# A change to a kernel

A Trainium2 kernel in raw Bass. Each change is traced through the code before it is run; then its result is given, and at the end why.

## The inputs

The reference program's inputs, by name, type and shape:

~~~text
L0_attn_x: float32 [4, 512, 128]
L0_attn_ln_g: float32 [128]
L0_attn_ln_b: float32 [128]
L0_attn_mh_g: float32 [8, 64]
L0_attn_mh_b: float32 [8, 64]
L0_attn_W_up_l: float32 [256, 128]
L0_attn_b_up_l: float32 [256]
L0_attn_W_up_r: float32 [512, 128]
L0_attn_b_up_r: float32 [512]
L0_attn_W_down: float32 [128, 512]
L0_attn_b_down: float32 [128]
L0_attn_conv_w: float32 [4]
L0_attn_conv_b: float32 []
L0_attn_W_skip: float32 [512, 256]
L0_attn_b_skip: float32 [512]
L0_attn_W_i: float32 [8, 256]
L0_attn_b_i: float32 [8]
L0_attn_W_f: float32 [8, 256]
L0_attn_b_f: float32 [8]
L0_attn_W_o: float32 [512, 256]
L0_attn_b_o: float32 [512]
L0_attn_W_q: float32 [512, 256]
L0_attn_b_q: float32 [512]
L0_attn_W_k: float32 [512, 256]
L0_attn_b_k: float32 [512]
L0_attn_W_v: float32 [512, 256]
L0_attn_b_v: float32 [512]
L0_ffn_w_router: float32 [128, 8]
L0_ffn_w1: float32 [8, 128, 512]
L0_ffn_b1: float32 [8, 512]
L0_ffn_w2: float32 [8, 512, 128]
L0_ffn_b2: float32 [8, 128]
~~~

## The kernel

This version passes the check below. Parts that the changes do not touch are left out, as marked.

~~~python
import math
from contextlib import ExitStack
import concourse.bass as bass
from concourse import mybir
F32 = mybir.dt.float32
F32R = mybir.dt.float32r
BF16 = mybir.dt.bfloat16
I32 = mybir.dt.int32
U32 = mybir.dt.uint32
ALU = mybir.AluOpType
ACT = mybir.ActivationFunctionType
AX_X = mybir.AxisListType.X
P = 128
D = 128
NT = 16
NB = 4
NC = 4
S = NC * P
NE = 8
F = 512
FC = F // P
NBLK = NT + NE - 1
W1C = F + FC
SLOT = D + 1
RING = 4
H = 8
HD = 64
HID = H * HD
# ... lines 29 to 34 stand in the diff
               ("thr", 16), ("blk", 24), ("reset16", 128), ("sel", 1024), ("decl", 128), ("decr", 4), ("reset", 512)):
    CONST[_n] = (_at, _w)
    _at += _w
NCONST = _at
FIRST, KEPT = CONST["mask"][0], CONST["sel"][0]
Q = P // NC
COPIES = Q // 8
COL = {"g": 0, "b": 1, "bshift": 2, "bul": 10, "bq": 12, "bk": 16, "bif": 20}
NCOL = 21
BROW = {"bv": 0, "bo": 512, "br": 1024, "bsk": 1536}
ROW = {"mhb": 0, "mhg": 512, "bdown": 1024, "cw": 1152, "cb": 1156}
NBROW, NROW = 2048, 1157
class Steps:
    def __init__(self, eng, sem):
        self.eng, self.sem, self.base, self.n = eng, sem, 0, 0
    def did(self, ins):
        ins.then_inc(self.sem, 1)
        self.n += 1
    def do(self, ins):
        self.did(ins)
        self.eng.wait_ge(self.sem, self.base + self.n)
    def settle(self):
        self.eng.wait_ge(self.sem, self.base + self.n)
    def loop(self, i, per):
        self.before = self.base + self.n
        self.base, self.n, self.per = self.before + i * per, 0, per
    def looped(self, count):
        assert self.n == self.per, (self.n, self.per)
        self.base, self.n = self.before + count * self.per, 0
def macaron(nc, x, consts, colpack, rowpack, w_router, w1, w2, b2, wul, wult, wurt, wqt, wkt, wskt, wvt, wot,
            wift, wdt, out):
    x_v = x.rearrange("(t p) d -> p t d", p=P)
    out_v = out.rearrange("(t p) d -> p t d", p=P)
    slots = [nc.dram_tensor(f"slots_{f}", [NBLK * P, SLOT], F32, kind="Internal").ap() for f in range(2)]
    by_token = [nc.dram_tensor(f"by_token_{f}", [NT * P + NBLK * P, D], F32, kind="Internal").ap() for f in range(2)]
    with ExitStack() as ctx:
        def sb(name, shape, dt=F32):
            return ctx.enter_context(nc.sbuf_tensor(name, shape, dt))
        def sem(name):
            return ctx.enter_context(nc.semaphore(name))
        bank = [ctx.enter_context(nc.psum_tensor(f"bank{i}", [P, 512], F32)) for i in range(8)]
        with ExitStack() as first:
            def whole(name, shape):
                return first.enter_context(nc.sbuf_tensor(name, shape, F32))
            W2 = whole("W2", [P, NE, FC, D])
            BROWS = whole("BROWS", [P, 4 * HID])
            WQT, WKT, WSKT = (whole(name, [P, 2, HID]) for name in ("WQT", "WKT", "WSKT"))
            whole("UNDER_WVL", [P, 2 * HID])
            WURT = whole("WURT", [P, HID])
            WCT = whole("WCT", [P, 256])
            whole("UNDER_XTL", [P, 512])
            XC = whole("XC", [P, 2, 512])
        with ExitStack() as second:
            second.enter_context(nc.sbuf_tensor("BEFORE_XN1", [P, NE * FC * D + 4 * HID], F32))
            XN1 = second.enter_context(nc.sbuf_tensor("XN1", [P, NT, SLOT], F32))
        WQH, WKH, WSKH = (sb(name, [P, 2, HID], F32R) for name in ("WQH", "WKH", "WSKH"))
# ... lines 91 to 96 left out
        X = sb("X", [P, NT, D])
# ... lines 98 to 113 left out
        IDB = sb("IDB", [P, P], BF16)
        MASKB = sb("MASKB", [P, 512], BF16)
# ... lines 116 to 129 left out
        XN0 = sb("XN0", [P, NT, SLOT])
        XN = [XN0, XN1]
        XNT = sb("XNT", [P, 4, 512])
        ST = sb("ST", [P, NT, 6])
        LNA = sb("LNA", [P, 8, NT])
        EX = sb("EX", [P, NT, NE])
        OH = sb("OH", [P, NT, NE])
        RT = sb("RT", [P, 8, NT])
        TOTE = sb("TOTE", [P, NE, NT])
        INCL = sb("INCL", [P, NE, NT])
        RK = sb("RK", [P, NT, NE])
        CMP = sb("CMP", [P, NE, NT])
# ... lines 142 to 145 left out
        POS = sb("POS", [P, NT], U32)
        MHALF = sb("MHALF", [P, NT])
# ... lines 148 to 164 left out
        F15 = sb("F15", [P, P])
        FL = sb("FL", [P, 2, P])
        AG = sb("AG", [P, 2, P])
        MM = sb("MM", [P, P])
        REST = sb("REST", [P, P])
        MHI, MMID = sb("MHI", [P, P], BF16), sb("MMID", [P, P], BF16)
        M3 = sb("M3", [P, P], BF16)
        ENDS, CARRY = sb("ENDS", [P, 2, NC]), sb("CARRY", [P, 2, NC])
        MIN, MINC = sb("MIN", [P, NC + 1]), sb("MINC", [P, NC])
        PAIR = sb("PAIR", [P, 2])
        GM = sb("GM", [P, 2, NC * NP_])
        IO = sb("IO", [P, 192])
        WHERE = sb("WHERE", [P, 16])
        SELR, DECLQ, HEADS = (sb(name, [P, P]) for name in ("SELR", "DECLQ", "HEADS"))
        CMASK, ROWM, PICK = sb("CMASK", [P, NC]), sb("ROWM", [P, NC * NP_]), sb("PICK", [P, NC, H])
        NMU, BIF = sb("NMU", [P, 2]), sb("BIF", [P, 2])
        AC = sb("AC", [P, NC, H])
        EW = sb("EW", [P, NC, H])
        DEC = sb("DEC", [P, NC, NP_])
        MINB = sb("MINB", [P, NC, NP_])
        E1 = sb("E1", [P, NP_, P])
        QS = sb("QS", [P, NP_, P])
        KW = sb("KW", [P, 2, H, HD])
        VX = sb("VX", [P, 2, H, HD + 1])
        RTH = sb("RTH", [P, HID])
        xn_flat = XN0[:, :, :].rearrange("p t w -> p (t w)")
        OT = xn_flat[:, 0:2 * HID].rearrange("p (i n) -> p i n", i=2)
        GR23 = sb("GR23", [P, 2, HID])
        GR = [xn_flat[:, 2 * HID:3 * HID], xn_flat[:, 3 * HID:4 * HID], GR23[:, 0, :], GR23[:, 1, :]]
        SK = [HT[:, i, :, :].rearrange("p c t -> p (c t)") for i in range(2)] + [SK23[:, i, :] for i in range(2)]
        DT = WVT[:, :, :].rearrange("p i (m t) -> p i m t", t=P)
        PT = WOT[:, :, :].rearrange("p i (m t) -> p i m t", t=P)
        w1r_flat = W1R[:, :, :].rearrange("p i n -> p (i n)")
        H2 = w1r_flat[:, 0:HID].rearrange("p (h d) -> p h d", h=H)
        SQ = w1r_flat[:, HID:2 * HID].rearrange("p (h d) -> p h d", h=H)
        CS = sb("CS", [P, NP_, HD + 1])
        DN = sb("DN", [P, 2, 2, NP_])
        HS = sb("HS", [P, 4, H])
        OUT = sb("OUT", [P, HID])
        B2R = OUT[:, :].rearrange("p (j d) -> p j d", j=RING)
        OUTT = sb("OUTT", [P, FC, P])
        CREDIT = sb("CREDIT", [1, 13])
        x_loaded = [sem(f"x_loaded_{q}") for q in range(4)]
        first_loaded, consts_loaded, cols_loaded = sem("first_loaded"), sem("consts_loaded"), sem("cols_loaded")
        ffn_loaded, attn_loaded = sem("ffn_loaded"), sem("attn_loaded")
        cleared, constants_cast = sem("cleared"), sem("constants_cast")
        counted, picks_ready = sem("counted"), sem("picks_ready")
        bif_scaled, bif_full, carry_ready = sem("bif_scaled"), sem("bif_full"), sem("carry_ready")
        fill_made, out_stored = sem("fill_made"), sem("out_stored")
        slots_filled = [sem(f"slots_filled_{f}") for f in range(2)]
        dve_step, pool_step = sem("dve_step"), sem("pool_step")
        def per_ffn(name):
            return [sem(f"{name}_{f}") for f in range(2)]
        def per_ffn_ring(name, n=RING):
            return [[sem(f"{name}_{f}_{i}") for i in range(n)] for f in range(2)]
# ... lines 220 to 226 stand in the diff
        h_full, relu_act, relu_dve = per_ffn("h_full"), per_ffn("relu_act"), per_ffn("relu_dve")
        y_full, y_ready, y_sent = per_ffn("y_full"), per_ffn("y_ready"), per_ffn_ring("y_sent")
        y_loaded, ffn_done = per_ffn_ring("y_loaded"), per_ffn("ffn_done")
        folds_ready, fold_full, folds_split = sem("folds_ready"), sem("fold_full"), sem("folds_split")
        skip_bias_ready = sem("skip_bias_ready")
        attn_consts = sem("attn_consts")
        w2_loaded, w_high, w_low = sem("w2_loaded"), sem("w_high"), sem("w_low")
        xt_high, xc_high, xc_low = sem("xt_high"), sem("xc_high"), sem("xc_low")
        a_var, a_rstd, z_ready, u_ready = sem("a_var"), sem("a_rstd"), sem("z_ready"), sem("u_ready")
        ubd_ready = sem("ubd_ready")
        pj_full, pj_free = sem("pj_full"), [sem(f"pj_free_{i}") for i in range(2)]
        tr_full, tr_free = sem("tr_full"), sem("tr_free")
        tanh_ready, xc_ready, rows_ready = sem("tanh_ready"), sem("xc_ready"), sem("rows_ready")
        rth_ready, m3_ready = sem("rth_ready"), sem("m3_ready")
        dm_full, dm_free, st_full, pt_ready = sem("dm_full"), sem("dm_free"), sem("st_full"), sem("pt_ready")
        hv_full, hv_read, cs_ready, qs_ready = sem("hv_full"), sem("hv_read"), sem("cs_ready"), sem("qs_ready")
        cen_ready, sq_ready, hvar_ready = sem("cen_ready"), sem("sq_ready"), sem("hvar_ready")
        hn_ready, outg_ready = sem("hn_ready"), sem("outg_ready")
        PJ = bank[0:2]
        TR, DM = bank[2], bank[3]
        SB = bank[4:6]
        NB_ = bank[6:8]
        PJ_USES = ["z", "x0", "x1", "v0", "o0", "gates", "r0", "q0", "q1", "q2", "q3", "k0", "k1", "k2", "k3", "s0",
                   *(f"{what}{c}" for c in range(1, NC) for what in "vors")]
        NPJ = len(PJ_USES)
        TR_USES = ["k0", "k1", "u0", "k2", "u1", "o0", "d0", "k3", "u2", "o1", "d1", "o2", "d2", "o3", "d3"]
        NTR = len(TR_USES)
        def pj_bank(use):
            return PJ_USES.index(use) % 2
        def pj_full_at(b, use):
            return pj_full, b * NPJ + PJ_USES.index(use) + 1
        def pj_read_at(b, use):
            return pj_free[pj_bank(use)], b * (NPJ // 2) + PJ_USES.index(use) // 2 + 2
        DM_USES = ["carry", "columns", *(f"{what}{c}" for c in range(NC) for what in ("even", "odd", "state"))]
        NDM = len(DM_USES)
        def dm_full_at(b, use):
            return dm_full, b * NDM + DM_USES.index(use) + 1
        def dm_read_at(b, use):
            return dm_free, b * NDM + DM_USES.index(use) + 2
        def tr_at(b, use):
            return b * NTR + TR_USES.index(use) + 1
        def tr_read_at(b, use):
            return tr_free, tr_at(b, use) + 1
        def tr_full_at(b, use):
            return tr_full, tr_at(b, use)
        block = ctx.enter_context(nc.Block())
        def over_blocks(eng, turn):
            for j in range(RING):
                turn(j, j, 0)
            with eng.Fori(1, NBLK // RING) as n:
                for j in range(RING):
                    turn(RING * n + j, j, n)
            for j in range(NBLK % RING):
                turn(NBLK // RING * RING + j, j, NBLK // RING)
        GROUPS = [[(0, NT // 2), (NT // 2, NT)], [(0, NT - 4), (NT - 4, NT)]]
        TAIL = NBLK // RING * RING
        @block.sync
        def _(sp):
            for q in range(4):
                sp.dma_start(X[:, 4 * q:4 * q + 4, :], x_v[:, 4 * q:4 * q + 4, :]).then_inc(x_loaded[q], 16)
            sp.dma_start(K[:, FIRST:], consts[:, FIRST:KEPT]).then_inc(consts_loaded, 16)
            sp.dma_start(COLS[:, :], colpack).then_inc(cols_loaded, 16)
            sp.dma_start(BROWS[:, :], rowpack[0:NBROW].partition_broadcast(P)).then_inc(cols_loaded, 16)
            sp.dma_start(ROWS[:, :], rowpack[NBROW:NBROW + NROW].partition_broadcast(P)).then_inc(cols_loaded, 16)
            sp.wait_ge(fill_made, 1)
            sp.dma_start(slots[0].rearrange("(k p) w -> p k w", p=P), FILL).then_inc(slots_filled[0], 16)
            sp.dma_start(W1[:, :, :], w1).then_inc(ffn_loaded, 16)
            sp.dma_start(W2[:, :, :, :], w2).then_inc(ffn_loaded, 16)
            sp.dma_start(B2[:, :, :], b2.partition_broadcast(P)).then_inc(ffn_loaded, 16)
            sp.dma_start(slots[1].rearrange("(k p) w -> p k w", p=P), FILL).then_inc(slots_filled[1], 16)
            for f in range(2):
                if f == 1:
                    sp.wait_ge(pj_full, NB * NPJ)
                    sp.dma_start(W2[:, :, :, :], w2).then_inc(w2_loaded, 16)
                def load_block(k, j):
                    sp.dma_start(XB[:, j, :], slots[f][bass.ds(k * P, P), :]).then_inc(xb_loaded[f][j], 16)
                def turn(k, j, n):
                    if isinstance(k, int) and k + RING >= NBLK:
                        return
# ... lines 306 to 312 stand in the diff
                    for j in range(RING):
                        turn(RING * n + j, j, n)
                for k in range(TAIL - RING, NBLK):
                    turn(k, k % RING, k // RING)
                for j in range(RING):
                    sp.wait_ge(y_sent[f][j], 16 * len(range(j, NBLK, RING)))
                if f == 0:
                    sp.wait_ge(slots_filled[1], 16)
                for q in range(4):
                    sp.dma_start(YG[:, 4 * q:4 * q + 4, :], by_token[f][512 * q:512 * (q + 1), :]
                                 .rearrange("(t p) d -> p t d", p=P)).then_inc(y_loaded[f][q], 16)
            for g in range(4):
                sp.wait_ge(ffn_done[1], 4 * g + 4)
                sp.dma_start(out_v[:, 4 * g:4 * g + 4, :], X[:, 4 * g:4 * g + 4, :]).then_inc(out_stored, 16)
            sp.wait_ge(out_stored, 64)
        @block.gpsimd
        def _(pool):
            g = nc.gpsimd
            step = Steps(pool, pool_step)
            step.did(g.memset(MHALF[:, :], -0.5))
            def count(at, pattern, base, per_partition):
                n = math.prod(num for _, num in pattern)
                return g.iota(IO[:, at:at + n], pattern, base=base, channel_multiplier=per_partition,
                              allow_small_or_imprecise_dtypes=True)
            step.did(count(0, [[0, 1]], 0, 1))
            step.did(count(1, [[-Q, 3]], -Q, 1))
            step.did(count(4, [[8, 3]], 8, 0))
            step.did(count(8, [[2, 4]], 0, 0))
            step.did(count(16, [[0, 4], [1, Q]], 0, 0))
            step.settle()
            count(144, [[1, NC], [0, H]], 0, 0).then_inc(counted, 1)
            step.did(g.memset(FILL, 0.0))
            step.settle()
            def rstd(f, group):
                lo, hi = GROUPS[f][group]
                pool.wait_ge(var_ready[f], group + 1)
                g.tensor_tensor(LNA[:, 5, lo:hi], LNA[:, 4, lo:hi], MHALF[:, lo:hi], ALU.pow).then_inc(rstd_ready[f], 1)
            def token_numbers(f):
                step.do(g.tensor_copy(XN[f][:, :, D], const("token")))
            def ffn(f):
                if f == 0:
                    rstd(0, 0)
                rstd(f, 1)
                if f == 0:
                    pool.wait_ge(consts_loaded, 16)
                    g.tensor_copy(FILL[:, :, D], const("fill")).then_inc(fill_made, 1)
                    g.memset(ZB[:, :, :], 1.0)
                    g.memset(VX[:, :, :, :], 1.0).then_inc(cleared, 1)
                token_numbers(f)
                pool.wait_ge(slots_filled[f], 16)
# ... lines 363 to 369 stand in the diff
                    g.indirect_dma_start(out=by_token[f],
                                         out_offset=bass.IndirectOffsetOnAxis(ap=IDX[:, j:j + 1], axis=0),
                                         in_=YB[:, j, :], in_offset=None).then_inc(y_sent[f][j], 16)
            def norms(b):
                pool.wait_ge(a_var, b + 1)
                g.tensor_tensor(LA[:, 6:8, :], LA[:, 4:6, :], MHALF[:, 0:8].rearrange("p (i j) -> p i j", i=2),
                                ALU.pow).then_inc(a_rstd, 1)
            def add_bdown(b):
                pool.wait_ge(u_ready, b + 1)
                g.tensor_tensor(UB[:, :, :], UB[:, :, :],
                                row("bdown", D).unsqueeze(1).to_broadcast([P, 4, D]), ALU.add).then_inc(ubd_ready, 1)
            def head_norm(b, c):
                n = b * NC + c
                pool.wait_ge(hvar_ready, n + 1)
                step.do(g.tensor_tensor(HS[:, 3, :], HS[:, 2, :], MHALF[:, 0:H], ALU.pow))
                step.do(g.tensor_tensor(H2[:, :, :], H2[:, :, :],
                                        HS[:, 3, :].unsqueeze(2).to_broadcast([P, H, HD]), ALU.mult))
                step.do(g.tensor_tensor(H2[:, :, :], H2[:, :, :],
                                        row("mhg", HID).rearrange("p (h d) -> p h d", h=H), ALU.mult))
                pool.wait_ge(*pj_read_at(b, f"s{c}"))
                g.tensor_tensor(H2[:, :, :].rearrange("p h d -> p (h d)"), H2[:, :, :].rearrange("p h d -> p (h d)"),
                                SK[c], ALU.add).then_inc(hn_ready, 1)
            def sequence(b, last):
                head_norm(b, 0)
                if not last:
                    norms(b + 1)
                if last:
                    rstd(1, 0)
                head_norm(b, 1)
                if not last:
                    add_bdown(b + 1)
                head_norm(b, 2)
                head_norm(b, 3)
            ffn(0)
            pool.wait_ge(cols_loaded, 48)
            norms(0)
            add_bdown(0)
            with pool.Fori(0, NB - 1) as b:
                step.loop(b, 3 * NC)
                sequence(b, False)
            step.looped(NB - 1)
            sequence(NB - 1, True)
            ffn(1)
        @block.scalar
        def _(act):
            a = nc.scalar
            act.dma_start(K[:, 0:FIRST], consts[:, 0:FIRST]).then_inc(first_loaded, 16)
            act.dma_start(WR[:, :], w_router).then_inc(first_loaded, 16)
            for dst, src in ((WULT[:, :], wult), (WURT[:, :], wurt), (WQT[:, :, :], wqt),
                             (WKT[:, :, :], wkt), (WSKT[:, :, :], wskt), (WVT[:, :, :], wvt), (WOT[:, :, :], wot),
                             (WIFT[:, :, :], wift), (WDT[:, :, :], wdt)):
                act.dma_start(dst, src).then_inc(attn_loaded, 16)
            def xn_channels(f, q):
                act.wait_ge(xt_full[f], q + 1)
                a.activation(XNT[:, q, :], bank[q % 2][:, :], ACT.Copy).then_inc(xt_copied[f], 1)
            def ffn(f):
# ... lines 426 to 429 left out
                if f == 0:
                    act.wait_ge(consts_loaded, 16)
                    a.activation(IDB[:, :], ident, ACT.Copy)
                    a.activation(MASKB[:, :], const("mask"), ACT.Copy)
# ... lines 434 to 438 left out
                    a.activation(WCH[:, :], bank[5][:, 0:256], ACT.Copy).then_inc(w_high, 1)
                    act.wait_ge(fold_full, 4)
                    act.wait_ge(skip_bias_ready, 1)
                    for high, i in ((WURH, 6), (WVH, 7), (WOH, 4)):
                        a.activation(high[:, :], bank[i][:, :], ACT.Copy).then_inc(w_high, 1)
                def x_block(k, j):
                    act.wait_ge(xbt_full[f], k + 1)
                    a.activation(XBT[:, j % 2, :], bank[j % 2][:, 0:P], ACT.Copy).then_inc(xbt_copied[f], 1)
                def relu(k, j):
                    act.wait_ge(h_full[f], 2 * k + 1)
                    for c in range(2):
                        ins = a.activation(HT[:, j % 2, c, :], bank[2 + j % 2][:, c * P:(c + 1) * P], ACT.Relu,
# ... lines 451 to 567 left out
                if not last:
                    head_qk(b + 1, 3)
                out_t(b, 2)
                if not last:
                    for m in range(4, 8):
                        head_qk(b + 1, m)
                    take(b + 1, 0, "s")
                    head_columns(b + 1)
                    decays(b + 1, 0, 0)
                out_t(b, 3)
            def split_weights():
                act.wait_ge(y_full[0], NBLK)
                act.wait_ge(attn_consts, 1)
                for high, weights in ((WQH, WQT), (WKH, WKT), (WSKH, WSKT)):
                    a.activation(high[:, :, :], weights[:, :, :], ACT.Copy).then_inc(w_high, 1)
            ffn(0)
            split_weights()
            head_in(0)
            head_silu(0)
            take(0, 0, "v")
            take(0, 0, "o")
            round_xc(0)
            head_gates(0)
            take(0, 0, "r")
            for m in range(8):
                head_qk(0, m)
            take(0, 0, "s")
            head_columns(0)
            decays(0, 0, 0)
            with act.Fori(0, NB - 1) as b:
                sequence(b, False)
            sequence(NB - 1, True)
            ffn(1)
        @block.tensor
        def _(pe):
            t_ = nc.tensor
            def mm(o, l, r, start=True, stop=True):
                return t_.matmul(o, l, r, start=start, stop=stop, skip_group_check=True)
            def mm3(o, l, r, start=True, stop=True):
                mm(o, l[0], r[0], start, False)
                mm(o, l[0], r[1], False, False)
                return mm(o, l[1], r[0], False, stop)
            def xn_channels(f, q):
                pe.wait_ge(xn_ready[f], 4 * q + 4)
                if q >= 2:
                    pe.wait_ge(xt_copied[f], q - 1)
                elif f == 1:
                    pe.wait_ge(*pj_read_at(NB - 1, PJ_USES[NPJ - 2 + q]))
                for j in range(4):
                    ins = t_.transpose(bank[q % 2][:, j * P:(j + 1) * P], XN[f][:, 4 * q + j, 0:D], ident)
                ins.then_inc(xt_full[f], 1)
            def logits(f, q):
                pe.wait_ge(xt_copied[f], q + 1)
                if f == 1:
                    pe.wait_ge(*dm_read_at(NB - 1, DM_USES[-1]))
# ... lines 623 to 628 stand in the diff
                for q in range(3 * f, 4):
                    xn_channels(f, q)
                    if q > 3 * f:
                        logits(f, q - 1)
                logits(f, 3)
                pe.wait_ge(onehot_ready[f], 1)
                oh = OH[:, :, :].rearrange("p t e -> p (t e)")
                mm(bank[2][:, 0:P], const("tri"), oh)
                mm(bank[2][:, P:2 * P], const("ones"), oh).then_inc(ranks_full[f], 1)
                if f == 0:
                    pe.wait_ge(attn_loaded, 144)
                    pe.wait_ge(folds_ready, 1)
                    for j in range(2):
                        ins = mm(bank[4][:, j * D:(j + 1) * D], WULT[:, 3 + j * P:3 + (j + 1) * P], TZ[:, :])
                    ins.then_inc(fold_full, 1)
                    pe.wait_ge(folds_ready, 2)
                    mm(bank[5][:, 0:256], TZ[:, :], WCT[:, :])
                    mm(bank[6][:, :], TZ[:, :], WURT[:, :], True, False)
                    mm(bank[6][:, :], ident[0:1, :], row("br", HID)[0:1, :], False, True).then_inc(fold_full, 1)
                    pe.wait_ge(folds_ready, 3)
                    for i, w, bias in ((7, WVT, "bv"), (4, WOT, "bo")):
                        for j in range(2):
                            mm(bank[i][:, :], FOLD[:, j, :], w[:, j, :], j == 0, False)
                        mm(bank[i][:, :], ident[0:1, :], row(bias, HID)[0:1, :], False, True).then_inc(fold_full, 1)
                    pe.wait_ge(bif_scaled, 1)
                    for i in range(2):
                        ins = mm(bank[3 - i][:, 2 * P:2 * P + 1], HEADS[32 * i:32 * i + H, :], col("bif", 0, 32 * i, 32 * i + H))
                    ins.then_inc(bif_full, 1)
                    pe.wait_ge(folds_split, 1)
                    pe.wait_ge(attn_consts, 1)
                pe.wait_ge(ffn_loaded, 48)
                if f == 1:
                    pe.wait_ge(w2_loaded, 16)
                pe.wait_ge(eid_ready[f], 1)
                def turn_x(k, j, n):
                    pe.wait_ge(xb_loaded[f][j], 16 * (n + 1))
                    t_.transpose(bank[j % 2][:, 0:P], XB[:, j, 0:D], ident).then_inc(xbt_full[f], 1)
                def up(k, j):
                    pe.wait_ge(xbt_copied[f], k + 1)
                    pe.wait_ge(w1_copied[f], k + 1)
                    for c in range(FC):
                        ins = mm(bank[2 + j % 2 + 2 * (c // 2)][:, (c % 2) * P:(c % 2 + 1) * P],
                                 W1R[:, j % 2, c * P:(c + 1) * P], XBT[:, j % 2, :])
                        if c % 2:
                            ins.then_inc(h_full[f], 1)
                def down(k, j, e):
                    pe.wait_ge(relu_act[f], k + 1)
                    pe.wait_ge(relu_dve[f], k + 1)
                    if not (isinstance(k, int) and k < 2):
                        pe.wait_ge(y_ready[f], k - 1)
                    for c in range(FC):
                        ins = mm(bank[6 + j % 2][:, 0:D], HT[:, j % 2, c, :], W2[:, e, c, :], c == 0, c == FC - 1)
                    ins.then_inc(y_full[f], 1)
                def turn(k, j, n):
                    e = pe.value_load(EID[0:1, bass.ds(k, 1)], min_val=0, max_val=NE - 1)
                    if not (isinstance(k, int) and k + 2 >= NBLK):
                        turn_x(k + 2, (j + 2) % RING, n + (j + 2) // RING)
# ... lines 686 to 691 stand in the diff
                over_blocks(pe, turn)
            def pj_wait(b, use):
                u = PJ_USES.index(use)
                pe.wait_ge(pj_free[u % 2], b * (NPJ // 2) + u // 2 + 1)
                return PJ[u % 2]
            def dm_wait(b, use):
                pe.wait_ge(dm_free, b * NDM + DM_USES.index(use) + 1)
                return DM
            def tr_wait(b, use):
                pe.wait_ge(tr_free, tr_at(b, use))
                return TR
            def head_z(b):
                pe.wait_ge(z_ready, b + 1)
                dst = pj_wait(b, "z")
                for j in range(4):
                    ins = t_.transpose(dst[:, j * P:(j + 1) * P], ZB[:, j, :], ident)
                ins.then_inc(pj_full, 1)
            def head_x(b):
                pe.wait_ge(*pj_read_at(b, "z"))
                for j in range(2):
                    at = slice(j * P, (j + 1) * P)
                    mm3(pj_wait(b, f"x{j}")[:, :], (WCH[:, at], WCL[:, at]), (XTH[:, :], XTL[:, :]))\
                        .then_inc(pj_full, 1)
            def head_gates(b):
                pe.wait_ge(xc_ready, b + 2)
                dst = pj_wait(b, "gates")
                for w in (1, 0):
                    for j in range(2):
                        for c in range(NC):
                            ins = mm(dst[c * Q:(c + 1) * Q, w * P:(w + 1) * P], WIF4[:, j, w, :],
                                     XC[:, j, c * P:(c + 1) * P], j == 0, j == 1)
                ins.then_inc(pj_full, 1)
            def head_carry(b):
                pe.wait_ge(carry_ready, b + 1)
                mm(dm_wait(b, "carry")[:, 0:2 * NC], SELR[:, :], ENDS[:, :, :].rearrange("p i c -> p (i c)"))\
                    .then_inc(dm_full, 1)
            def head_qk(b, high, low, name, between=None):
                if name == "q":
                    pe.wait_ge(xc_low, b + 1)
                for m in range(4):
                    if m == 1 and between:
                        between()
                    dst = pj_wait(b, f"{name}{m}")
                    for j in range(2):
                        at = slice(m * P, (m + 1) * P)
                        ins = mm3(dst[:, :], (high[:, j, at], low[:, j, at]), (XCH[:, j, :], XCL[:, j, :]),
                                  j == 0, j == 1)
                    ins.then_inc(pj_full, 1)
            def head_columns(b):
                pe.wait_ge(rows_ready, b + 1)
                dst = dm_wait(b, "columns")
                for i in range(2):
                    t_.transpose(dst[:, i * P:(i + 1) * P], AG[:, i, :], ident)
                mm(dst[:, 2 * P:2 * P + 2 * NC * NP_], DECLQ[:, :], GM[:, :, :].rearrange("p i n -> p (i n)"))\
                    .then_inc(dm_full, 1)
# ... lines 747 to 751 left out
            def project(b, c, what):
# ... lines 753 to 759 left out
                if what == "s":
                    mm(dst[:, :], ONESR[:, :], SKIPB[:, :], True, False)
# ... lines 762 to 764 left out
            def decays(b, c, hf):
                dm_wait(b, f"{('even', 'odd')[hf]}{c}")
                mm(DM[:, :], IDB[:, :], MASKB[:, :], True, False)
                for m in range(4):
                    h = 2 * m + hf
                    ins = mm(DM[:, m * P:(m + 1) * P], SELQ[:, c, h * P:(h + 1) * P], M3[:, :], False, m == 3)
                ins.then_inc(dm_full, 1)
            def state_decays(b, c):
                dm_wait(b, f"state{c}")
                for m in range(4):
                    ins = mm(DM[:, m * P:(m + 1) * P], SELQ[:, c, 2 * m * P + HD:2 * m * P + HD + P], M3[:, :])
                ins.then_inc(dm_full, 1)
            def scores(b, c):
# ... lines 778 to 780 left out
                for m in range(4):
                    for hf in range(2):
                        rows = slice(hf * HD, (hf + 1) * HD)
                        ins = mm(SB[hf][:, m * P:(m + 1) * P], KT[rows, m, c * P:(c + 1) * P],
# ... lines 785 to 787 left out
            def from_state(b, c):
# ... lines 789 to 795 left out
                for m in range(4):
                    for hf in range(2):
                        rows = slice(hf * HD, (hf + 1) * HD)
                        mm(NB_[hf][:, m * 65:(m + 1) * 65], QS[rows, m, :], CS[rows, m, :], m == 0, False)
            def to_state(b, c):
# ... lines 801 to 803 left out
                for h in range(H):
                    rows = slice((h % 2) * HD, (h % 2 + 1) * HD)
                    ins = mm(dst[rows, (h // 2) * 65:(h // 2 + 1) * 65], KW[:, c % 2, h, :], VX[:, c % 2, h, :])
                ins.then_inc(tr_full, 1)
            def values(b, c):
                pe.wait_ge(*pj_read_at(b, f"v{c}"))
                for hf in range(2):
                    pe.wait_ge(pt_ready, 2 * (b * NC + c) + hf + 2)
                    for m in range(4):
                        ins = mm(NB_[hf][:, m * 65:(m + 1) * 65], PT[:, hf, m, :], VX[:, c % 2, 2 * m + hf, :],
# ... lines 814 to 821 left out
            def down_out(b, c):
                dst = tr_wait(b, f"d{c}")
                for m in range(4):
                    ins = mm(dst[:, 0:D], OUTT[:, m, :], WDT[:, m, :], m == 0, m == 3)
# ... lines 826 to 832 left out
                else:
                    k_tokens(b, 0)
                if c >= 2:
                    transpose_out(b, c - 2)
                if last and c == 3:
                    xn_channels(1, 0)
                if nxt:
                    project(*nxt, "v")
                decays(b, c, 1)
                if c >= 2:
                    down_out(b, c - 2)
                if nxt:
                    project(*nxt, "o")
                if last and c == 3:
                    xn_channels(1, 1)
                if more:
                    k_tokens(b, c + 1)
                elif not last:
                    head_gates(b + 1)
                state_decays(b, c)
                if last and c == 3:
                    xn_channels(1, 2)
                if nxt:
                    project(*nxt, "r")
                if more:
                    project(b, c + 1, "s")
                if c == 2 and not last:
                    head_z(b + 1)
                from_state(b, c)
                if more:
                    to_state(b, c)
                values(b, c)
                if last and c == 3:
                    for q in range(3):
                        logits(1, q)
                if c == 2 and not last:
                    head_x(b + 1)
            def open_sequence(b):
                head_columns(b)
                pe.wait_ge(m3_ready, b + 1)
                decays(b, 0, 0)
                scores(b, 0)
            def sequence(b, last):
                for c in range(NC):
                    chunk(b, c, last)
                if last:
                    for c in (2, 3):
                        transpose_out(b, c)
                        down_out(b, c)
                    return
                head_qk(b + 1, WQH, WQL, "q", lambda: head_carry(b + 1))
                transpose_out(b, 2)
                head_qk(b + 1, WKH, WKL, "k", lambda: down_out(b, 2))
                project(b + 1, 0, "s")
                open_sequence(b + 1)
# ... lines 888 to 893 stand in the diff
            project(0, 0, "o")
            head_gates(0)
            project(0, 0, "r")
            pe.wait_ge(w_low, 1)
            head_qk(0, WQH, WQL, "q", lambda: head_carry(0))
            head_qk(0, WKH, WKL, "k")
            project(0, 0, "s")
            open_sequence(0)
            with pe.Fori(0, NB - 1) as b:
                sequence(b, False)
            sequence(NB - 1, True)
            ffn(1)
        @block.vector
        def _(dve):
            v = nc.vector
            step = Steps(dve, dve_step)
            do, did = step.do, step.did
            def bc(ap, shape):
                return ap.unsqueeze(len(ap.shape)).to_broadcast(shape)
            def moments(st, w, n):
                did(v.tensor_tensor(w[:, 0, :], st[:, :, 1], st[:, :, 4], ALU.add))
                did(v.tensor_tensor(w[:, 1, :], st[:, :, 1], st[:, :, 4], ALU.subtract))
                do(v.tensor_tensor(w[:, 2, :], st[:, :, 2], st[:, :, 5], ALU.add))
                did(v.tensor_scalar(w[:, 0, :], w[:, 0, :], 0.5, None, ALU.mult))
                do(v.scalar_tensor_tensor(out=w[:, 1, :], in0=w[:, 1, :], scalar=0.25, in1=w[:, 1, :],
                                          op0=ALU.mult, op1=ALU.mult))
                do(v.scalar_tensor_tensor(out=w[:, 3, :], in0=w[:, 2, :], scalar=1.0 / n, in1=w[:, 1, :],
                                          op0=ALU.mult, op1=ALU.add))
            def combine(f, q):
                dve.wait_ge(y_loaded[f][q], 16)
                for t in range(4 * q, 4 * q + 4):
                    v.scalar_tensor_tensor(out=X[:, t, :], in0=YG[:, t, :], scalar=RT[:, 3, t:t + 1],
                                           in1=X[:, t, :], op0=ALU.mult, op1=ALU.add).then_inc(ffn_done[f], 1)
                dve.wait_ge(ffn_done[f], 4 * q + 4)
            def layer_moments(f, group):
                lo, hi = GROUPS[f][group]
                for t in range(lo, hi):
                    if f == 0 and t % 4 == 0:
                        dve.wait_ge(x_loaded[t // 4], 16)
                    did(v.bn_stats(ST[:, t, :], X[:, t, :]))
                step.settle()
                moments(ST[:, lo:hi, :], LNA[:, :, lo:hi], D)
                v.tensor_scalar(LNA[:, 4, lo:hi], LNA[:, 3, lo:hi], 1e-5, None, ALU.add).then_inc(var_ready[f], 1)
            def layer_norm(f, group):
                dve.wait_ge(rstd_ready[f], group + 1)
                for t in range(*GROUPS[f][group]):
                    v.tensor_scalar(XN[f][:, t, 0:D], X[:, t, :], LNA[:, 0, t:t + 1], LNA[:, 5, t:t + 1],
                                    ALU.subtract, ALU.mult).then_inc(xn_ready[f], 1)
            def ffn(f):
                if f == 0:
                    layer_moments(0, 0)
                layer_moments(f, 1)
                if f == 0:
                    layer_norm(0, 0)
                layer_norm(f, 1)
# ... lines 949 to 953 left out
                logits = bank[3][:, 0:NT * NE].rearrange("p (t e) -> p t e", e=NE)
                do(v.tensor_reduce(RT[:, 0, :], logits, AX_X, ALU.max))
                do(v.tensor_tensor(OH[:, :, :], logits, bc(RT[:, 0, :], [P, NT, NE]), ALU.is_equal))
                rev = const("rev").unsqueeze(1).to_broadcast([P, NT, NE])
                do(v.tensor_tensor(OH[:, :, :], OH[:, :, :], rev, ALU.mult))
                do(v.tensor_reduce(RT[:, 1, :], OH[:, :, :], AX_X, ALU.max))
                v.tensor_tensor(OH[:, :, :], rev, bc(RT[:, 1, :], [P, NT, NE]), ALU.is_equal)\
                    .then_inc(onehot_ready[f], 1)
                v.tensor_tensor(EX[:, :, :], logits, bc(RT[:, 0, :], [P, NT, NE]), ALU.subtract)\
                    .then_inc(shifted[f], 1)
                dve.wait_ge(ranks_full[f], 1)
                do(v.tensor_copy(TOTE[:, :, :], bank[2][:, P:2 * P].rearrange("p (t e) -> p e t", e=NE)))
                do(v.tensor_tensor_scan(INCL[:, :, :].rearrange("p e t -> p (e t)"), const("reset16"),
                                        TOTE[:, :, :].rearrange("p e t -> p (e t)"), 0.0, ALU.mult, ALU.add))
                do(v.tensor_tensor(CMP[:, :, :], bc(INCL[:, :, NT - 1], [P, NE, NT]),
                                   const("thr").unsqueeze(1).to_broadcast([P, NE, NT]), ALU.is_gt))
# ... lines 970 to 973 left out
                do(v.scalar_tensor_tensor(out=INCL[:, :, :], in0=bc(EB[:, 2, :], [P, NE, NT]), scalar=float(P),
                                          in1=INCL[:, :, :], op0=ALU.mult, op1=ALU.add))
                do(v.tensor_tensor(RK[:, :, :], bank[2][:, 0:P].rearrange("p (t e) -> p t e", e=NE),
# ... lines 977 to 979 left out
                v.tensor_copy(POS[:, :], RT[:, 4, :]).then_inc(pos_ready[f], 1)
# ... lines 981 to 1005 left out
                def relu(k, j):
                    dve.wait_ge(h_full[f], 2 * k + 2)
                    for c in range(2):
                        ins = v.tensor_scalar(HT[:, j % 2, 2 + c, :], bank[4 + j % 2][:, c * P:(c + 1) * P],
                                              W1R[:, j % 2, F + 2 + c:F + 3 + c], 0.0, ALU.add, ALU.max)
                    ins.then_inc(relu_dve[f], 1)
                def add_b2(k, j):
                    dve.wait_ge(y_full[f], k + 1)
                    v.tensor_tensor(YB[:, j, :], bank[6 + j % 2][:, 0:D], B2R[:, j, :], ALU.add).then_inc(y_ready[f], 1)
# ... lines 1015 to 1077 left out
            def attn_setup():
# ... lines 1079 to 1091 left out
                do(v.tensor_copy(FOLD[:, :, :].rearrange("p j c -> p (j c)"), bank[4][:, 0:2 * D]))
# ... lines 1093 to 1116 left out
                for i in range(2):
                    did(v.tensor_copy(BIF[:, i:i + 1], bank[3 - i][:, 2 * P:2 * P + 1]))
                dve.wait_ge(w_high, 1)
                did(v.tensor_tensor(WCL[:, :], bank[5][:, 0:256], WCH[:, :].bitcast(F32), ALU.subtract))
                for n, (low, high, i) in enumerate(((WURL, WURH, 6), (WVL, WVH, 7), (WOL, WOH, 4))):
                    dve.wait_ge(w_high, n + 2)
                    did(v.tensor_tensor(low[:, :], bank[i][:, :], high[:, :].bitcast(F32), ALU.subtract))
# ... lines 1124 to 1331 left out
def _shape_constants(np):
# ... lines 1333 to 1346 left out
    put("thr", np.tile(P * np.arange(NT), (P, 1)))
    put("fill", NT * P + P * np.arange(NBLK)[None, :] + p)
    put("token", P * np.arange(NT)[None, :] + p)
    put("blk", np.tile(np.arange(24), (P, 1)))
    put("reset", np.tile(np.arange(S) % P != 0, (P, 1)))
    put("reset16", np.tile(np.arange(NE * NT) % NT != 0, (P, 1)))
    return k
def kernel(**inputs):
# ... lines 1355 to 1376 left out
    arrays = {
        "x": a["x"].reshape(NT * P, D), "consts": _shape_constants(np), "colpack": cols, "rowpack": rows,
# ... lines 1379 to 1389 left out
    args.append(nc.dram_tensor("out", (NT * P, D), F32, kind="ExternalOutput").ap())
# ... lines 1391 to 1393 left out
~~~

## The check

Each version is built for the chip and then run in the instruction-level simulator with its race detector on. The run must end, and the outputs must be finite and agree with the reference within bounds. A version can fail by a data race, a semaphore race, a deadlock, NaN or inf, wrong values, a read of memory that it has not written, or a refusal by the build. The simulator fills memory that was never written with NaN and refuses most reads of bytes that still belong to an earlier tile.

## Change 1, to the kernel above

~~~diff
--- before.py
+++ after.py
@@ -29,6 +29,7 @@
 NP_ = H // 2
 CAP = 15.0
 NEG = -1.0e30
+EARLY = 11
 CONST = {}
 _at = 0
 for _n, _w in (("ident", 128), ("tri", 128), ("ones", 128), ("mask", 512), ("fill", 23), ("token", 16), ("rev", 8),
@@ -220,7 +221,7 @@
         var_ready, rstd_ready, xn_ready = per_ffn("var_ready"), per_ffn("rstd_ready"), per_ffn("xn_ready")
         xt_full, xt_copied, logits_full = per_ffn("xt_full"), per_ffn("xt_copied"), per_ffn("logits_full")
         shifted, exp_ready, onehot_ready = per_ffn("shifted"), per_ffn("exp_ready"), per_ffn("onehot_ready")
-        ranks_full, pos_ready, scattered = per_ffn("ranks_full"), per_ffn("pos_ready"), per_ffn("scattered")
+        ranks_full, pos_ready, scattered = per_ffn("ranks_full"), per_ffn("pos_ready"), per_ffn_ring("scattered", 2)
         eid_ready, xb_loaded = per_ffn("eid_ready"), per_ffn_ring("xb_loaded")
         xbt_full, xbt_copied, w1_copied = per_ffn("xbt_full"), per_ffn("xbt_copied"), per_ffn("w1_copied")
         idx_copied = per_ffn("idx_copied")
@@ -306,7 +307,8 @@
                     sp.wait_ge(xbt_full[f], k + 1)
                     sp.wait_ge(idx_copied[f], k + 1)
                     load_block(k + RING, j)
-                sp.wait_ge(scattered[f], 16 * NT)
+                sp.wait_ge(scattered[f][0], 16 * EARLY)
+                sp.wait_ge(scattered[f][1], 16 * (NT - EARLY))
                 for j in range(RING):
                     load_block(j, j)
                 with sp.Fori(0, TAIL // RING - 1) as n:
@@ -363,7 +365,7 @@
                 pool.wait_ge(pos_ready[f], 1)
                 for t in range(NT):
                     g.indirect_dma_start(out=slots[f], out_offset=bass.IndirectOffsetOnAxis(ap=POS[:, t:t + 1], axis=0),
-                                         in_=XN[f][:, t, :], in_offset=None).then_inc(scattered[f], 16)
+                                         in_=XN[f][:, t, :], in_offset=None).then_inc(scattered[f][t // EARLY], 16)
                 for k in range(NBLK):
                     j = k % RING
                     pool.wait_ge(y_ready[f], k + 1)
@@ -623,6 +625,9 @@
                 for t in range(4 * q, 4 * q + 4):
                     ins = mm(bank[3][:, t * NE:(t + 1) * NE], XNT[:, q, t % 4 * P:(t % 4 + 1) * P], WR[:, :])
                 ins.then_inc(logits_full[f], 1)
+            def spin(n):
+                for _ in range(n):
+                    mm(bank[6][:, :], IDB[:, :], MASKB[:, :])
             def ffn(f):
                 if f == 0:
                     pe.wait_ge(first_loaded, 32)
@@ -686,6 +691,8 @@
                     if not (isinstance(k, int) and k + 1 >= NBLK):
                         up(k + 1, (j + 1) % RING)
                     down(k, j, e)
+                pe.wait_ge(scattered[f][0], 16 * EARLY)
+                spin(24)
                 turn_x(0, 0, 0)
                 turn_x(1, 1, 0)
                 up(0, 0)
@@ -888,6 +895,8 @@
                 transpose_out(b, 3)
                 down_out(b, 3)
             ffn(0)
+            pe.wait_ge(y_loaded[0][0], 16)
+            spin(12)
             head_z(0)
             head_x(0)
             project(0, 0, "v")
~~~

### Trace

1. The hunks in order.
 - `EARLY = 11`: a module constant.
 - `scattered` becomes `per_ffn_ring("scattered", 2)`: two semaphores per ffn, four in all instead of two.
 - SP: the wait for `16 * NT` becomes two waits, `16 * 11` and `16 * 5`.
 - Pool: each scatter increments `scattered[f][t // EARLY]`.
 - PE: new `spin(n)` issues n matmuls of `IDB` and `MASKB` into all of `bank[6]`.
 - PE `ffn(f)`: a wait on `scattered[f][0]` and `spin(24)` before `turn_x(0, 0, 0)`.
 - PE after `ffn(0)`: a wait on `y_loaded[0][0]` and `spin(12)` before `head_z(0)`.

2. Counts of `scattered`. For t = 0, 10, 11, 15 the index `t // 11` is 0, 0, 1, 1. Semaphore 0 receives 11 increments of 16, total 176. Semaphore 1 receives 5, total 80. SP waits for 176 and `16 * (16 - 11)` = 80. Can a partial sum of several DMAs satisfy a wait? The Trainium skill's page "DMA: Bandwidth & Descriptors" warns that two DMAs in flight on one semaphore can fill each other's counts. Each wait here asks for the whole total of its own semaphore, so no mixture of 11 (or 5) DMAs reaches it early. A single semaphore with a wait at 176 of 256 would have been open to that; the split removes it. The list index never passes 1.

3. SP's loads from `slots[f]` still follow all 16 scatters, since both waits stand before `load_block(j, j)`. The slot fill precedes the scatters through `slots_filled[f]`. Each f has its own pair, so no clear or offset for the second ffn is needed. Other uses of `scattered` in omitted lines cannot be inspected; the printed users all carry the second index. The declared semaphores come to roughly 135, below the 256 on the core, of which some are reserved.

4. Can the PE wait for `scattered[f][0]` close a cycle? The Pool scatters need `slots_filled[f]`, `pos_ready[f]` and its own token copy. `pos_ready` comes from DVE after `ranks_full[f]`, which PE increments earlier in the same `ffn`, before the new wait. For f = 0, SP fills `slots[0]` after `fill_made`, which needs only Pool work and `consts_loaded`. For f = 1, `slots_filled[1]` is a DMA that SP issued before its loop. Pool reaches `ffn(1)` after `head_norm(3, 3)`, which needs `hvar_ready` and the read of `s3`, both fed by PE work before `ffn(1)`. Nothing in the chain needs `turn_x(0)` or a later PE instruction. No cycle.

5. Operands of `spin`. `IDB` is [128, 128] BF16 and `MASKB` [128, 512] BF16, both SBUF; the output is 512 fp32 columns, exactly one 2 KiB bank. The same operand pair is already used in `decays` as `mm(DM[:, :], IDB[:, :], MASKB[:, :], True, False)`. The values reach no reader if each later group starts afresh; that is checked below.

6. Who writes `IDB` and `MASKB` before the first spin? ACT does, in `ffn(0)`, with no increment of their own. Is the PE read ordered? ACT later issues the `WCH` copy with `w_high` and three more copies. The PSUM page of the Trainium skill gives ScalarE's queue as strict FIFO and says attached increments fire at completion. DVE waits `w_high` up to `n + 2` = 4, and PE waits `folds_split` before `ffn_loaded`. The line that increments `folds_split` is left out. Its name and position match the subtraction loop, but the order can be cross-checked: PE waits `relu_act`-type signals only later, so these do not help the spin. A second chain is available to the ordinary `attn_consts` wait, whose ACT relation is partly unseen. The printed evidence favours a closed order: `folds_split` exists so that PE may reuse the fold banks, and DVE's subtractions read those only after `w_high` has advanced.

7. `bank[6]` in ffn 0. Earlier it holds the `WURT` fold, `mm(bank[6][:, :], TZ[:, :], WURT[:, :], True, False)` plus its bias. ACT copies it to `WURH`; DVE subtracts it to `WURL`. Formerly the next PE write there was `down(0)`, well after; the spin comes much earlier. Does it collide with those readers? The DVE loop order is banks 6, 7, 4, and each step waits for the ACT copy of that bank. `up(0, 0)` also rewrites `bank[4]`, the last of the three. A `folds_split` raised after the splits thus puts both readers of bank 6 before the spin. The increment itself is unseen, which leaves a small doubt; no printed line contradicts it.

8. After the spin in either ffn, `down` for k = 0 writes `bank[6]` columns 0 to 127 with `c == 0` as start. PE matmuls complete in program order, so the two writers are ordered. The PSUM page states that `first_mm` clears the written-bits of the whole bank in the quadrants written, so c = 0 overwrites and c = 1 to 3 add. The spin residue does not enter `y`. `turn_x` and `up(0)` touch banks 0, 1, 2 and 4 only.

9. The second spin, after `ffn(0)`. The last `down` into bank 6 is k = 22 (j = 2, even), read by DVE in `add_b2(22, ...)`. Can `spin(12)` start during that read? PE waits `y_loaded[0][0]` ≥ 16. That DMA is issued by SP after `y_sent[0][j]` ≥ `16 * len(range(j, 23, 4))`, that is 96, 96, 96, 80 for j = 0 to 3. The Pool DMA for k = 22 follows `y_ready[0]` ≥ 23, incremented by that very `add_b2`. The chain DVE, Pool, DMA, SP, DMA, PE covers every reader of bank 6. `y_loaded[0][0]` has a single increment in ffn 0, so 16 is the full count; DVE waiting on it too consumes nothing.

10. Could that wait hang? SP needs `y_sent`, `slots_filled[1]` and nothing from PE's attention part. All PE work that `y_sent` needs is in `ffn(0)`, already issued. It closes.

11. First attention use of `bank[6]` as `NB_[0]`. `from_state` uses `m == 0` as start and False afterwards: m = 0 clears the bank's bits, and m = 1 to 3 at columns 65, 130, 195 find clear bits and overwrite. The spin set all 512 columns' bits, but the clear covers the entire bank, so no -1e30 mask value is added. The flag in `values` is in lines left out. Before this change `down` had left bits set on columns 0 to 127, so columns 65 to 127 already demanded a clear or zeroing; the printed start convention supplies it for all columns.

12. `bank[6]` at `ffn(1)`. Its last attention user is `values(3, 3)`. PE runs `transpose_out(3, 3)` and `down_out(3, 3)`, whose input is the head output computed from that bank. Then it waits `onehot_ready[1]`, `eid_ready[1]` and the scatters, all downstream of the output that `down_out` feeds. The readers have finished before `spin(24)`. `DM`, `TR` and `SB` are untouched.

13. Weighing. Counts agree (176 and 80), no wait forms a cycle, and all spin results are cleared by a starting matmul. The riskiest new access is `spin(12)` over the bank that `add_b2` for k = 22 reads; `pe.wait_ge(y_loaded[0][0], 16)` closes it through `y_sent` and `y_ready`. The residual risk is the unseen `folds_split` increment and the unseen start flag of `values`. The forecast is that the version passes.

Verdict before the run: it passes the check (chance of passing: 88 in 100).

### Result

The version passed the check.

## Why change 1 passed

A near version failed with a semaphore race:

~~~text
SemaphoreRace: PE (I-1452) waits for semaphore $144 scattered_0 >= 176, which can be met by Pool (I-266) (incremented it to 16), Pool (I-269) (incremented it to 32), Pool (I-272) (incremented it to 48), Pool (I-275) (incremented it to 64), Pool (I-278) (incremented it to 80), Pool (I-281) (incremented it to 96), Pool (I-284) (incremented it to 112), Pool (I-287) (incremented it to 128), Pool (I-290) (incremented it to 144), Pool (I-293) (incremented it to 160), Pool (I-296) (incremented it to 176) and also by Pool (I-281) (incremented it to 96), Pool (I-284) (incremented it to 112), Pool (I-287) (incremented it to 128), Pool (I-290) (incremented it to 144), Pool (I-293) (incremented it to 16 [cut]
~~~

From that version to this one:

~~~diff
--- before.py
+++ after.py
@@ -30,4 +30,5 @@
 CAP = 15.0
 NEG = -1.0e30
+EARLY = 11
 CONST = {}
 _at = 0
@@ -221,5 +222,5 @@
         xt_full, xt_copied, logits_full = per_ffn("xt_full"), per_ffn("xt_copied"), per_ffn("logits_full")
         shifted, exp_ready, onehot_ready = per_ffn("shifted"), per_ffn("exp_ready"), per_ffn("onehot_ready")
-        ranks_full, pos_ready, scattered = per_ffn("ranks_full"), per_ffn("pos_ready"), per_ffn("scattered")
+        ranks_full, pos_ready, scattered = per_ffn("ranks_full"), per_ffn("pos_ready"), per_ffn_ring("scattered", 2)
         eid_ready, xb_loaded = per_ffn("eid_ready"), per_ffn_ring("xb_loaded")
         xbt_full, xbt_copied, w1_copied = per_ffn("xbt_full"), per_ffn("xbt_copied"), per_ffn("w1_copied")
@@ -307,5 +308,6 @@
                     sp.wait_ge(idx_copied[f], k + 1)
                     load_block(k + RING, j)
-                sp.wait_ge(scattered[f], 16 * NT)
+                sp.wait_ge(scattered[f][0], 16 * EARLY)
+                sp.wait_ge(scattered[f][1], 16 * (NT - EARLY))
                 for j in range(RING):
                     load_block(j, j)
@@ -364,5 +366,5 @@
                 for t in range(NT):
                     g.indirect_dma_start(out=slots[f], out_offset=bass.IndirectOffsetOnAxis(ap=POS[:, t:t + 1], axis=0),
-                                         in_=XN[f][:, t, :], in_offset=None).then_inc(scattered[f], 16)
+                                         in_=XN[f][:, t, :], in_offset=None).then_inc(scattered[f][t // EARLY], 16)
                 for k in range(NBLK):
                     j = k % RING
@@ -690,5 +692,5 @@
                         up(k + 1, (j + 1) % RING)
                     down(k, j, e)
-                pe.wait_ge(scattered[f], 16 * 11)
+                pe.wait_ge(scattered[f][0], 16 * EARLY)
                 spin(24)
                 turn_x(0, 0, 0)
~~~

The easiest place to break was PE's early wait on the scatters. In the near version Pool raised one `scattered[f]` sixteen times while PE waited with `pe.wait_ge(scattered[f], 16 * 11)`. The message lists two sets of Pool increments that can both meet 176: I-266 to I-296, and another that begins at I-281. The second list is cut. Sixteen DMAs can raise a total of 256, so 176 does not say which scatters finished.

Now `.then_inc(scattered[f][t // EARLY], 16)` sends t = 0 to 10 to semaphore 0 and t = 11 to 15 to semaphore 1. The totals are 176 and 80. PE waits for all 176, and SP waits for both totals before `load_block(j, j)`. Every wait names a complete set.

The rule comes from the message. The DMA page of the Trainium skill agrees, warning that in-flight DMAs sharing a semaphore can fill each other's counts.

In the near version SP still waited for all 256 before loading, and the partial wait only gated `spin(24)`. Wrong data from it on a chip therefore looks unlikely (not run).

The other new risk, `spin(12)` over the bank that `add_b2` reads at k = 22, is ordered by `pe.wait_ge(y_loaded[0][0], 16)` through `y_sent` and `y_ready`.

The trace in hindsight. The forecast was right. Step 2 decided it: it recounted 176 and 80 and named the hazard of a 176-of-256 wait, which is the near version's fault. Step 9 correctly closed `spin(12)`.

Step 4 is false in one place: "which needs only Pool work and `consts_loaded`". Before the `fill_made` copy Pool also runs `rstd(0, 0)` and `rstd(0, 1)`, which wait for `var_ready[0]` at 1 and 2 from DVE. No cycle follows, since those DVE moments come from the loaded `X`.

Steps 6 and 7 rested on the unprinted `folds_split` increment, and step 11 on the unprinted flag in `values`. The pass settles these for the checker only.

To carry over. When a wait for only some of the DMAs on a semaphore is added, check that every increment it does not count is ordered after the wait or after the increments that it counts. If one is ordered after neither, order it so, or give the early group its own semaphore with a wait for its full total.
